# A change to a kernel

A Trainium2 kernel in raw Bass. Each change is traced through the code before it is run; then its result is given, and at the end why.

## The inputs

From the reference program:

~~~python
kernel_name = 'mk_flamingo_gated_d4_seqx_r4_63bc36'
~~~

The reference program's inputs, by name, type and shape:

~~~text
x: float32 [4, 1024, 256]
ctx_1024: float32 [4, 77, 256]
mask_BxSxS2_ik1: int32 [4, 1024, 77]
g_xattn: float32 [4]
g_ffn: float32 [4]
L0_xattn_Wq: float32 [256, 256]
L0_xattn_bq: float32 [256]
L0_xattn_Wk: float32 [256, 256]
L0_xattn_bk: float32 [256]
L0_xattn_Wv: float32 [256, 256]
L0_xattn_bv: float32 [256]
L0_xattn_Wo: float32 [256, 256]
L0_xattn_bo: float32 [256]
L0_ffn_prototypes: float32 [32, 256]
L0_ffn_B: float32 [32, 16, 256]
L0_ffn_A: float32 [32, 256, 16]
L0_ffn_bias: float32 [32, 256]
L0_ffn_temp: float32 []
L1_xattn_w_kv: float32 [256, 2048]
L1_xattn_w_q: float32 [256, 1024]
L1_xattn_w_out1: float32 [1024, 256]
L1_xattn_w_out2: float32 [256, 256]
L1_xattn_gamma: float32 [256]
L1_ffn_w_gate: float32 [1024, 256]
L1_ffn_w_up: float32 [1024, 256]
L1_ffn_w_down: float32 [256, 1024]
L2_xattn_Wk1: float32 [16, 256, 16]
L2_xattn_Wv1: float32 [16, 256, 16]
L2_xattn_Wq1: float32 [16, 256, 16]
L2_xattn_Wo1: float32 [256, 256]
L2_xattn_bo1: float32 [256]
L2_xattn_Wk2: float32 [16, 256, 16]
L2_xattn_Wv2: float32 [16, 256, 16]
L2_xattn_Wq2: float32 [16, 256, 16]
L2_xattn_Wo2: float32 [256, 256]
L2_xattn_bo2: float32 [256]
L2_xattn_Wf: float32 [256, 256]
L2_xattn_bf: float32 [256]
L2_xattn_g1: float32 [256]
L2_xattn_b1: float32 [256]
L2_xattn_g2: float32 [256]
L2_xattn_b2: float32 [256]
L2_xattn_g3: float32 [256]
L2_xattn_b3: float32 [256]
L2_ffn_router_indices: int32 [512, 2]
L2_ffn_routing_weights: float32 [512, 8]
L2_ffn_gate_up_proj: float32 [8, 256, 512]
L2_ffn_gate_up_proj_bias: float32 [8, 512]
L2_ffn_down_proj: float32 [8, 256, 256]
L2_ffn_down_proj_bias: float32 [8, 256]
L3_xattn_Wq: float32 [256, 256]
L3_xattn_bq: float32 [256]
L3_xattn_Wk: float32 [256, 256]
L3_xattn_bk: float32 [256]
L3_xattn_Wv: float32 [256, 256]
L3_xattn_bv: float32 [256]
L3_ffn_gate_kernel: float32 [256, 8]
L3_ffn_w0_kernel: float32 [8, 256, 512]
L3_ffn_w1_kernel: float32 [8, 256, 512]
L3_ffn_wo_kernel: float32 [8, 512, 256]
~~~

## The kernel

This version passes the check below. Parts that the changes do not touch are left out, as marked.

~~~python
from contextlib import ExitStack
import concourse.bass as bass
from concourse import mybir
import numpy as np
P = 128
D = 256
KD = D // P
B, S = 4, 1024
T = B * S // P
TB = S // P
CH = 4
CT = CH * P
NC = 77
H = 16
HH = 8
HK = HH * NC
BK = HK // 2
KCH = -(-HK // P)
KLAST = HK - (KCH - 1) * P
UN = 2 * CH
PBUF = 4
# ... lines 22 to 53 left out
class Chip:
    def __init__(self, nc, ctx):
        self.nc, self.ctx = nc, ctx
    def keep(self, name, shape, dt=F32):
        return self.ctx.enter_context(self.nc.sbuf_tensor(name, shape, dt))
# ... lines 59 to 78 left out
def wide(ap, shape):
    return ap.to_broadcast(shape)
# ... lines 81 to 118 left out
def fold_stage(chip, dram):
    nc, w = chip.nc, chip.w
    scale, gate = 0.125, chip.gates[:, 1:2]
    G, UNITS = T // CH, 2 * T
# ... lines 123 to 126 left out
    with ExitStack() as ctx:
        def sb(name, shape, dt=F32):
            return ctx.enter_context(nc.sbuf_tensor(f"L1_{name}", shape, dt))
        def sem(name):
            return ctx.enter_context(nc.semaphore(f"L1_{name}"))
        S_ps = [ctx.enter_context(nc.psum_tensor(f"L1_scores{i}", [P, 2, 512], F32)) for i in range(2)]
        T_ps = ctx.enter_context(nc.psum_tensor("L1_turned", [P, 1024], F32))
        R_ps = [ctx.enter_context(nc.psum_tensor(f"L1_ring{i}", [P, 512], F32)) for i in range(2)]
        xn, xT = sb("xn", [P, CH, D]), sb("xT", [P, 2, KD, CT])
        prob, probT = sb("prob", [P, PBUF, HK]), sb("probT", [P, 2, 2, KCH, CT])
        oT, res = sb("oT", [P, KD, CT]), sb("res", [P, CH, D])
        mx, sm, rc = sb("mx", [P, 2, HH]), sb("sm", [P, 4, HH]), sb("rc", [P, 4, HH])
# ... lines 139 to 144 left out
        values = sb("values", [P, B - 1, KD, 2 * KCH, P])
# ... lines 146 to 154 left out
        ring_full, ring_free = sem("ring_full"), sem("ring_free")
        s_full, shifted, exp_done, inv_done, p_done = sem("s_full"), sem("shifted"), sem("exp_done"), sem("inv_done"), sem("p_done")
# ... lines 157 to 182 left out
        FILL = ring_fills()
# ... lines 184 to 198 left out
        def _(pe):
# ... lines 200 to 230 left out
            def bank(fill):
                pe.wait_ge(ring_free, fill + 1)
                return R_ps[fill % 2]
            def turn_x(g):
                pe.wait_ge(xn_done, CH * (g + 1))
                for k in range(KD):
                    o = bank(FILL["x", g, k])
                    for i in range(CH):
                        mm = nc.tensor.transpose(o[:, i * P:(i + 1) * P], xn[:, i, k * P:(k + 1) * P], chip.ident[:])
                    mm.then_inc(ring_full, 1)
            def scores(U):
                g, u = divmod(U, UN)
                i, hf = u // 2, u % 2
# ... lines 244 to 251 left out
            def turn(U):
                pe.wait_ge(p_done, U + 1)
                pe.wait_ge(t_free, U + 1)
                for c in range(KCH):
                    mm = nc.tensor.transpose(T_ps[0:rows(c), c * P:(c + 1) * P], prob[:, U % PBUF, c * P:c * P + rows(c)], chip.ident[:])
                mm.then_inc(t_full, 1)
            def gather(g, k, part):
                b = batch_of(g)
                o = bank(FILL["o", g, k])
                for r in PARTS[part]:
                    hf, c = divmod(r, KCH)
# ... lines 263 to 268 left out
            def combine(g, i):
                if i == 0:
                    pe.wait_ge(ring_free, emptied("o", g, KD - 1))
                o = bank(FILL["c", g, i])
                for k in range(KD):
                    mm = nc.tensor.matmul(o[:, 0:D], oT[:, k, i * P:(i + 1) * P], w["L1_Wo"][:, k, :], start=(k == 0), stop=(k == KD - 1))
                mm.then_inc(ring_full, 1)
            def sum_weights():
                pe.wait_ge(abs_done, 3)
                o = bank(FILL["w",])
                nc.tensor.matmul(o[:, 0:3], chip.ones[:], rowsum[:], start=True, stop=True).then_inc(ring_full, 1)
# ... lines 280 to 338 left out
        def _(act):
            act.sem_inc(ring_free, 2)
            def filled(fill):
                act.wait_ge(ring_full, fill + 1)
                return R_ps[fill % 2]
            def copy(dst, src):
                nc.scalar.activation(dst, src, ACT.Copy).then_inc(taken[0], 1)
            def normalise(g, i):
                j = g % 2
                if i == 0:
                    act.wait_ge(rstd_done, g + 1)
                    if g:
                        act.wait_ge(ring_full, FILL["x", g - 1, KD - 1] + 1)
                nc.scalar.activation(xn[:, i, :], tile(g, i), ACT.Identity, bias=nb[:, j, i:i + 1], scale=rs[:, j, i:i + 1]).then_inc(xn_done, 1)
            def turn_x(g):
                for k in range(KD):
                    nc.scalar.activation(xT[:, g % 2, k, :], filled(FILL["x", g, k])[:], ACT.Copy).then_inc(ring_free, 1)
            def exp(U):
                act.wait_ge(shifted, U + 3)
                nc.scalar.activation(prob[:, U % PBUF, :], prob[:, U % PBUF, :], ACT.Exp, scale=scale).then_inc(exp_done, 1)
            def turn(U):
                g, u = divmod(U, UN)
                i, hf = u // 2, u % 2
                act.wait_ge(t_full, U + 1)
                nc.scalar.activation(probT[:, g % 2, hf, :, i * P:(i + 1) * P], T_ps[:, 0:KCH * P].rearrange("p (c t) -> p c t", t=P),
                                     ACT.Copy).then_inc(t_free, 1)
            def gather(g, k):
                nc.scalar.activation(oT[:, k, :], filled(FILL["o", g, k])[:], ACT.Relu).then_inc(ring_free, 1)
            def combine(g, i):
                o = filled(FILL["c", g, i])
                if g:
                    act.wait_ge(x_done, CH * (g - 1) + i + 1)
                nc.scalar.activation(res[:, i, :], o[:, 0:D], ACT.Copy).then_inc(ring_free, 1)
# ... lines 372 to 377 left out
            def sum_weights():
                o = filled(FILL["w",])
                nc.scalar.activation(sums[:], o[:, 0:3], ACT.Copy).then_inc(ring_free, 1)
# ... lines 381 to 413 left out
        def _(dve):
# ... lines 415 to 440 left out
            def unit(U):
                dve.wait_ge(s_full, U + 1)
# ... lines 443 to 445 left out
                if U >= PBUF:
                    dve.wait_ge(t_full, U - PBUF + 1)
                nc.vector.tensor_tensor(prob[:, U % PBUF, :].rearrange("p (a h k) -> p a h k", a=2, k=NC), s,
                                        wide(m.unsqueeze(3), [P, 2, 4, NC]), ALU.subtract).then_inc(shifted, 1)
            def total(U):
                dve.wait_ge(exp_done, U + 1)
                link(nc.vector.tensor_reduce(sm[:, U % 4, :], prob[:, U % PBUF, :].rearrange("p (h k) -> p h k", k=NC), AX.X, ALU.add))
                nc.vector.reciprocal(rc[:, U % 4, :], sm[:, U % 4, :]).then_inc(inv_done, 1)
# ... lines 454 to 472 left out
            dve.sem_inc(shifted, 2)
            for s in range(UNITS + 2 * UN):
                g, u = divmod(s, UN)
                if s < UNITS:
                    unit(s)
                if 1 <= s <= UNITS:
                    total(s - 1)
# ... lines 480 to 485 left out
                if 0 <= s - MEAN_AT - 1 < 9:
                    to_ternary(*divmod(s - MEAN_AT - 1, 3))
        @block.gpsimd
        def _(pool):
# ... lines 490 to 508 left out
            def divide(U):
                pool.wait_ge(inv_done, U + 1)
                p = prob[:, U % PBUF, :].rearrange("p (h k) -> p h k", k=NC)
                nc.gpsimd.tensor_tensor(p, p, wide(rc[:, U % 4, :].unsqueeze(2), [P, HH, NC]), ALU.mult).then_inc(p_done, 1)
# ... lines 513 to 519 left out
            for s in range(UNITS + 3 * UN):
                g, u = divmod(s, UN)
                if 0 <= s - 2 < UNITS:
                    divide(s - 2)
# ... lines 524 to 527 left out
                if 2 <= g <= G + 1 and u >= 5:
                    update(g - 2, u - 5)
                if g >= 3 and u == 0:
                    update(g - 3, 3)
LAG = 3
def attend_stage(chip, dram):
# ... lines 534 to 546 stand in the diff
        qT = sb("qT", [P, 2, KD, CT])
        kT, kblk = sb("kT", [P, 2, B * NC]), sb("kblk", [P, 2, 2, 4, NC])
        crep = chip.arena[:, 0:KD * B * 3 * NC].rearrange("p (k b n) -> p k b n", k=KD, b=B)
        vstrip = sb("vstrip", [P, B, 2, 256])
        prob, probT = sb("prob", [P, PBUF, HK]), sb("probT", [P, 2, 2, KCH, CT])
        oT, res = sb("oT", [P, 2, CT]), sb("res", [P, CH, D])
        mx, sm, rc = sb("mx", [P, 2, HH]), sb("sm", [P, 4, HH]), sb("rc", [P, 4, HH])
# ... lines 554 to 556 left out
        mask_i, maskb, identb = sb("mask_i", [P, TB, NC], I32), sb("maskb", [P, 2, TB, NC], BF16), sb("identb", [P, P], BF16)
# ... lines 558 to 561 left out
        ring_full, ring_free = sem("ring_full"), sem("ring_free")
        s_full, shifted, exp_done, inv_done, p_done = sem("s_full"), sem("shifted"), sem("exp_done"), sem("inv_done"), sem("p_done")
        t_full, t_free = sem("t_full"), sem("t_free")
        x_done = sem("x_done")
        dve_step, pool_step = sem("dve_step"), sem("pool_step")
        block = ctx.enter_context(nc.Block())
        AT, WIDTH, HEAD = (0, 32, 96, 160, 224), (32, 64, 64, 64, 32), (0, 0, 2, 4, 6)
# ... lines 569 to 583 stand in the diff
            return FILL[use] + 3
        @block.sync
        def _(sp):
            def mask(b):
                if b:
                    sp.wait_ge(masks_done, b)
# ... lines 590 to 600 left out
        def _(pe):
# ... lines 602 to 604 left out
            def bank(fill):
                pe.wait_ge(ring_free, fill + 1)
                return R_ps[fill % 2]
            def project():
                for m in range(2):
                    o = bank(FILL["k", m])
# ... lines 611 to 613 left out
                    mm.then_inc(ring_full, 1)
            def values(b):
                o = bank(FILL["v", b])[:].rearrange("p (f n) -> p f n", f=2)
                pe.wait_ge(rep_done, KD)
                wv = [w["L0_Wv"][:, k, :].rearrange("p (f n) -> p f n", f=2) for k in range(KD)]
                for c in range(KCH):
                    start = c * P % NC
                    for k in range(KD):
# ... lines 622 to 634 stand in the diff
                o = bank(FILL["q", g, m])
                for k in range(KD):
                    mm = nc.tensor.matmul(o[:], w["L0_Wq"][:, k, m * P:(m + 1) * P], xT[:, k, :], start=(k == 0), stop=(k == KD - 1))
# ... lines 638 to 657 stand in the diff
                for c in range(KCH):
                    mm = nc.tensor.transpose(T_ps[0:rows(c), c * P:(c + 1) * P], prob[:, U % PBUF, c * P:c * P + rows(c)], chip.ident[:])
                mm.then_inc(t_full, 1)
            def gather(g, m):
                b = g // 2
                o = bank(FILL["o", g, m])
                pe.wait_ge(t_free, 1 + UN * g + 7 + m)
                if m == 0 and g % 2 == 0:
                    pe.wait_ge(v_done, b + 1)
                for n, strips in enumerate(ROUNDS):
                    for c, j in strips:
                        at = AT[c] + 32 * j - 16 * HEAD[c]
                        mm = nc.tensor.matmul(o[32 * j:32 * j + 32, :], vstrip[0:rows(c), b, m, at:at + 32], probT[0:rows(c), g % 2, m, c, :],
                                              start=(n == 0), stop=(n == 1), skip_group_check=True)
                mm.then_inc(ring_full, 1)
            def combine(g, i):
                if i == 0:
                    pe.wait_ge(ring_free, emptied("o", g, 1))
                o = bank(FILL["c", g, i])
# ... lines 677 to 711 stand in the diff
            def filled(fill):
                act.wait_ge(ring_full, fill + 1)
                return R_ps[fill % 2]
            def project():
                for m in range(2):
                    o = filled(FILL["k", m])
# ... lines 718 to 731 stand in the diff
                i, hf = u // 2, u % 2
                act.wait_ge(t_full, U + 1)
                nc.scalar.activation(probT[:, g % 2, hf, :, i * P:(i + 1) * P], T_ps[:, 0:KCH * P].rearrange("p (c t) -> p c t", t=P),
                                     ACT.Copy).then_inc(t_free, 1)
            def gather(g, m):
                o = filled(FILL["o", g, m])
                nc.scalar.activation(oT[:, m, :], o[:], ACT.Identity, bias=chip.col("L0_xattn_bv")[:, m:m + 1]).then_inc(ring_free, 1)
            def combine(g, i):
                o = filled(FILL["c", g, i])
                if g:
                    act.wait_ge(x_done, CH * (g - 1) + i + 1)
                nc.scalar.activation(res[:, i, :], o[:, 0:D], ACT.Identity, scale=gate).then_inc(ring_free, 1)
            def normalise(g, i):
                j = g % 2
                if i == 0:
                    act.wait_ge(rstd_done, g + 1)
                    if g:
# ... lines 749 to 788 stand in the diff
            def link(ins):
                ins.then_inc(dve_step, 1)
                dve.wait_ge(dve_step, step.up())
            def stats(g, half):
                j = g % 2
# ... lines 794 to 801 left out
            def blocks(b):
                if b == 0:
                    dve.wait_ge(ring_free, emptied("k", 1))
                for m in range(2):
                    ins = nc.vector.tensor_tensor(kblk[:, b % 2, m], wide(kT[:, m, b * NC:(b + 1) * NC].unsqueeze(1), [P, 4, NC]),
                                                  wide(chip.headmask[:, HH + 2:HH + 6].unsqueeze(2), [P, 4, NC]), ALU.mult)
                ins.then_inc(blocks_done, 1)
            def masks(b):
                dve.wait_ge(mask_in, 16 * (b + 1))
# ... lines 811 to 823 stand in the diff
                nc.vector.reciprocal(rc[:, U % 4, :], sm[:, U % 4, :]).then_inc(inv_done, 1)
            dve.wait_ge(chip.loaded, N_LOADED)
            for g in range(2):
# ... lines 827 to 841 stand in the diff
                    if u < 2:
                        stats(g + 2, u)
                if g + 2 < G and u == 4:
                    if g % 2:
# ... lines 846 to 851 stand in the diff
            def link(ins):
                ins.then_inc(pool_step, 1)
                pool.wait_ge(pool_step, step.up())
            def rstd(g):
                j = g % 2
# ... lines 857 to 862 left out
            def values(b):
                v = vstrip[:, b].rearrange("p f (h d) -> p f h d", d=16)
                pool.wait_ge(ring_free, emptied("v", b))
                nc.gpsimd.tensor_tensor(v, v, wide(chip.headmask[:, HH + 6:HH + 22].unsqueeze(1).unsqueeze(3), [P, 2, 16, 16]), ALU.mult
                                        ).then_inc(v_done, 1)
            def divide(U):
                pool.wait_ge(inv_done, U + 1)
                nc.gpsimd.tensor_tensor(prob[:, U % PBUF, :].rearrange("p (h k) -> p h k", k=NC),
                                        prob[:, U % PBUF, :].rearrange("p (h k) -> p h k", k=NC),
                                        wide(rc[:, U % 4, :].unsqueeze(2), [P, HH, NC]), ALU.mult).then_inc(p_done, 1)
# ... lines 873 to 877 left out
            def replicate():
                for k in range(KD):
                    nc.gpsimd.tensor_copy(crep[:, k].rearrange("p b (j n) -> p b j n", n=NC),
                                          wide(chip.ctxT[:, k, :].rearrange("p (b n) -> p b n", n=NC).unsqueeze(2), [P, B, 3, NC])).then_inc(rep_done, 1)
            nc.gpsimd.tensor_copy(identb[:], chip.ident[:]).then_inc(identb_done, 1)
            pool.wait_ge(chip.loaded, N_LOADED)
            replicate()
            link(nc.gpsimd.tensor_scalar(gvec[:], chip.vec("L0_xattn_bo"), 1.0, gate, ALU.mult, ALU.mult))
            rstd(0)
            rstd(1)
# ... lines 888 to 895 stand in the diff
                    values(g // 2 + 1)
                if 1 <= g <= G and u == 7:
                    update(g - 1, 0)
                if g >= 2 and u < 3:
                    update(g - 2, u + 1)
def cross_stage(chip, dram):
# ... lines 902 to 904 left out
    G, UNITS = T // CH, 2 * T
    LAST = UNITS + 5 * UN
    HERE = G - 2
    with ExitStack() as ctx:
        def sb(name, shape, dt=F32):
            return ctx.enter_context(nc.sbuf_tensor(f"L2_{name}", shape, dt))
        def sem(name):
            return ctx.enter_context(nc.semaphore(f"L2_{name}"))
        S_ps = [ctx.enter_context(nc.psum_tensor(f"L2_scores{i}", [P, 2, 512], F32)) for i in range(2)]
        T_ps = ctx.enter_context(nc.psum_tensor("L2_turned", [P, 1024], F32))
        R_ps = [ctx.enter_context(nc.psum_tensor(f"L2_ring{i}", [P, 512], F32)) for i in range(2)]
        xn, xT = sb("xn", [P, CH, D]), sb("xT", [P, KD, CT])
        qT = sb("qT", [P, 2, KD, CT])
        kT, kblk = sb("kT", [P, 2, B * NC]), sb("kblk", [P, 2, 2, 4, NC])
        vstrip = sb("vstrip", [P, B, 2, 256])
        prob, probT = sb("prob", [P, PBUF, HK]), sb("probT", [P, 2, 2, KCH, CT])
        oT = sb("oT", [P, 2, CT])
        mx, sm, rc = sb("mx", [P, 2, HH]), sb("sm", [P, 4, HH]), sb("rc", [P, 4, HH])
# ... lines 923 to 942 left out
        xn_done, ring_full, ring_free = sem("xn_done"), sem("ring_full"), sem("ring_free")
        s_full, shifted, exp_done, inv_done, p_done = sem("s_full"), sem("shifted"), sem("exp_done"), sem("inv_done"), sem("p_done")
# ... lines 945 to 959 left out
        def ring_uses(g, u):
            uses = []
            if g + 1 < G:
                uses += {0: [("x", g + 1, dh) for dh in range(KD)], 1: [("q", g + 1, 0)], 2: [("q", g + 1, 1)]}.get(u, [])
            if 1 <= g <= G:
                uses += {3: [("o", g - 1, 0)], 4: [("o", g - 1, 1)], 5: [("c", g - 1, 0)], 6: [("c", g - 1, 1)]}.get(u, [])
            if 3 <= g < G + 3:
                uses += {0: [("n", g - 3, dh) for dh in range(KD)], 1: [("f", g - 3, 0)], 2: [("f", g - 3, 1)], 5: [("f", g - 3, 2)], 6: [("f", g - 3, 3)]}.get(u, [])
            if g == 0:
                uses += {3: [("t", dh) for dh in range(KD)], 4: [("e", 0)], 5: [("e", 1)], 6: [("v", 0)]}.get(u, [])
            if u == 7 and g % 2 and g // 2 + 1 < B:
                uses += [("v", g // 2 + 1)]
            return uses
        def ring_fills():
            order = [("x", 0, dh) for dh in range(KD)] + [("k", 0), ("k", 1), ("b",)] + [("q", 0, m) for m in range(2)]
            for s in range(LAST):
                order += ring_uses(*divmod(s, UN))
            return {use: at for at, use in enumerate(order)}
        FILL = ring_fills()
# ... lines 979 to 981 left out
        def _(sp):
            def rows_in(g):
                if g >= 2:
                    sp.wait_ge(ring_full, FILL["x", g - 1, 1] + 1)
# ... lines 986 to 989 left out
                sp.dma_start(xn[:], dram["a"][:, g * CH:(g + 1) * CH, :]).then_inc(xn_done, 16)
# ... lines 991 to 1004 left out
        def _(pe):
            for name in WEIGHTS["L2"]:
                pe.wait_ge(chip.w_in[name], 16)
            def bank(*use):
                pe.wait_ge(ring_free, FILL[use] + 1)
                return R_ps[FILL[use] % 2]
            def project():
                for m in range(2):
# ... lines 1013 to 1016 left out
                    mm.then_inc(ring_full, 1)
            def values(b):
# ... lines 1019 to 1026 left out
                mm.then_inc(ring_full, 1)
            def turn_x(g, dh):
# ... lines 1029 to 1036 left out
                mm.then_inc(ring_full, 1)
            def query(g, m):
# ... lines 1039 to 1043 left out
                mm.then_inc(ring_full, 1)
            def bias():
# ... lines 1046 to 1049 left out
                mm.then_inc(ring_full, 1)
            def scores(U):
                g, u = divmod(U, UN)
                i, hf, b = u // 2, u % 2, g // 2
# ... lines 1054 to 1057 left out
                pe.wait_ge(shifted, U + 1)
# ... lines 1059 to 1061 left out
                mm.then_inc(s_full, 1)
            def turn(U):
                pe.wait_ge(p_done, U + 1)
                pe.wait_ge(t_free, U + 1)
                for ch in range(KCH):
                    mm = nc.tensor.transpose(T_ps[0:rows(ch), ch * P:(ch + 1) * P], prob[:, U % PBUF, ch * P:ch * P + rows(ch)], chip.ident[:])
                mm.then_inc(t_full, 1)
            def gather(g, m):
                b = g // 2
                o = bank("o", g, m)
                pe.wait_ge(t_free, 1 + UN * g + 7 + m)
# ... lines 1073 to 1079 left out
                mm.then_inc(ring_full, 1)
            def combine(g, half):
# ... lines 1082 to 1090 left out
                mm.then_inc(ring_full, 1)
            def turn_n(p, dh):
# ... lines 1093 to 1096 left out
                mm.then_inc(ring_full, 1)
            def forward(p, i):
# ... lines 1099 to 1105 left out
                mm.then_inc(ring_full, 1)
            def turn_tail(dh):
# ... lines 1108 to 1110 left out
                mm.then_inc(ring_full, 1)
            def finish_tail(m):
# ... lines 1113 to 1119 left out
                mm.then_inc(ring_full, 1)
            piece = {"x": turn_x, "q": query, "o": gather, "c": combine, "n": turn_n, "f": forward, "v": values, "t": turn_tail, "e": finish_tail}
# ... lines 1122 to 1135 left out
        def _(act):
            act.sem_inc(ring_free, 2)
            def filled(*use):
                act.wait_ge(ring_full, FILL[use] + 1)
                return R_ps[FILL[use] % 2]
            def project():
                for m in range(2):
                    nc.scalar.activation(kT[:, m, :], filled("k", m)[:, 0:B * NC], ACT.Copy).then_inc(ring_free, 1)
            def values(b):
                nc.scalar.activation(vstrip[:, b].rearrange("p f n -> p (f n)"), filled("v", b)[:], ACT.Copy).then_inc(ring_free, 1)
            def turn_x(g, dh):
                nc.scalar.activation(xT[:, dh, :], filled("x", g, dh)[:], ACT.Copy).then_inc(ring_free, 1)
            def query(g, m):
                nc.scalar.activation(qT[:, g % 2, m, :], filled("q", g, m)[:], ACT.Copy).then_inc(ring_free, 1)
            def gather(g, m):
                nc.scalar.activation(oT[:, m, :], filled("o", g, m)[:], ACT.Copy).then_inc(ring_free, 1)
            def combine(g, half):
                o = filled("c", g, half)
                if g >= 2:
                    act.wait_ge(n_done, CH * (g - 1))
                nc.scalar.activation(r[:, g % 2, 2 * half:2 * half + 2, :].rearrange("p i d -> p (i d)"), o[:], ACT.Relu, scale=2.0).then_inc(ring_free, 1)
# ... lines 1157 to 1166 left out
            def exp(U):
                act.wait_ge(shifted, U + 3)
                nc.scalar.activation(prob[:, U % PBUF, :], prob[:, U % PBUF, :], ACT.Exp, scale=scale).then_inc(exp_done, 1)
            def turn(U):
                g, u = divmod(U, UN)
                i, hf = u // 2, u % 2
# ... lines 1173 to 1177 left out
            def normalise(p, i):
# ... lines 1179 to 1196 left out
            piece = {"x": turn_x, "q": query, "o": gather, "c": combine, "n": turn_n, "f": forward, "v": values, "t": turn_tail, "e": finish_tail}
# ... lines 1198 to 1217 left out
        def _(dve):
# ... lines 1219 to 1229 left out
            def unit(U):
# ... lines 1231 to 1238 left out
            def total(U):
                dve.wait_ge(exp_done, U + 1)
                link(nc.vector.tensor_reduce(sm[:, U % 4, :], prob[:, U % PBUF, :].rearrange("p (h k) -> p h k", k=NC), AX.X, ALU.add))
                nc.vector.reciprocal(rc[:, U % 4, :], sm[:, U % 4, :]).then_inc(inv_done, 1)
# ... lines 1243 to 1343 left out
        def _(pool):
# ... lines 1345 to 1358 left out
            def values(b):
                v = vstrip[:, b].rearrange("p f (h d) -> p f h d", d=16)
                pool.wait_ge(ring_free, emptied("v", b))
                nc.gpsimd.tensor_tensor(v, v, wide(chip.headmask[:, HH + 6:HH + 22].unsqueeze(1).unsqueeze(3), [P, 2, 16, 16]), ALU.mult
                                        ).then_inc(v_done, 1)
            def divide(U):
                pool.wait_ge(inv_done, U + 1)
                nc.gpsimd.tensor_tensor(prob[:, U % PBUF, :].rearrange("p (h k) -> p h k", k=NC),
                                        prob[:, U % PBUF, :].rearrange("p (h k) -> p h k", k=NC),
                                        wide(rc[:, U % 4, :].unsqueeze(2), [P, HH, NC]), ALU.mult).then_inc(p_done, 1)
# ... lines 1369 to 1439 left out
    order = order or range(len(phases))
# ... lines 1441 to 1463 left out
        self.order = list(order or range(len(per)))
# ... lines 1465 to 1477 left out
def experts_stage(chip, dram):
# ... lines 1479 to 1482 left out
    with ExitStack() as ctx:
        def sb(name, shape, dt=F32):
            return ctx.enter_context(nc.sbuf_tensor(f"L0F_{name}", shape, dt))
        def sem(name):
            return ctx.enter_context(nc.semaphore(f"L0F_{name}"))
        def ps(name, shape):
            return ctx.enter_context(nc.psum_tensor(f"L0F_{name}", shape, F32))
# ... lines 1490 to 1493 left out
        xn, xT = sb("xn", [P, 2, D]), sb("xT", [P, 2, KD, P])
# ... lines 1495 to 1500 left out
        G, Gb = sb("G", [P, 2, NE]), sb("Gb", [P, 2, NE])
# ... lines 1502 to 1511 left out
        def _(pe):
# ... lines 1513 to 1518 left out
            def turn_x(t, p):
                pe.wait_ge(s["xn_done"], t + 1)
                pe.wait_ge(s["xT_free"], t + 1)
                for k in range(KD):
                    mm = nc.tensor.transpose(xT_ps[:, k * P:(k + 1) * P], xn[:, p, k * P:(k + 1) * P], chip.ident[:])
                mm.then_inc(s["xT_full"], 1)
# ... lines 1525 to 1580 left out
        def _(dve):
# ... lines 1582 to 1600 left out
            def normalise(t, p):
                dve.wait_ge(s["rstd_done"], t + 1)
                nc.vector.tensor_scalar(xn[:, p, :], tile_of(chip, t), mv[:, p, 0:1], rs[:, p:p + 1],
                                        ALU.subtract, ALU.mult).then_inc(s["xn_done"], 1)
# ... lines 1605 to 1666 left out
def ternary_stage(chip, dram):
# ... lines 1668 to 1679 left out
    with ExitStack() as ctx:
        def sb(name, shape, dt=F32):
            return ctx.enter_context(nc.sbuf_tensor(f"L1F_{name}", shape, dt))
        def ps(name, shape, dt=F32):
            return ctx.enter_context(nc.psum_tensor(f"L1F_{name}", shape, dt))
# ... lines 1685 to 1687 left out
        xn, xq, xT = sb("xn", [P, 8, D]), sb("xq", [P, 2, D]), sb("xT", [P, 4, KD, P], BF16)
# ... lines 1689 to 1709 left out
        def _(pe):
            def turn_x(t):
# ... lines 1712 to 1858 left out
def front_stage(chip, dram, a):
    nc, w = chip.nc, chip.w
    G, E = T // CH, 8
# ... lines 1862 to 1872 left out
    with ExitStack() as ctx:
        def sb(name, shape, dt=F32):
            return ctx.enter_context(nc.sbuf_tensor(f"L3_{name}", shape, dt))
        def ps(name):
            return ctx.enter_context(nc.psum_tensor(f"L3_{name}", [P, 512], F32))
        def sem(name):
            return ctx.enter_context(nc.semaphore(f"L3_{name}"))
# ... lines 1880 to 1888 left out
        xT = sb("xT", [P, 6, CT])
        pr = sb("pr", [P, 2, CH, NC])
        mx, nmx, sm, rc, rcg = sb("mx", [P, 2, CH]), sb("nmx", [P, 2, CH]), sb("sm", [P, 2, CH]), sb("rc", [P, CH]), sb("rcg", [P, 2, CH])
# ... lines 1892 to 1908 left out
        t_full, t_copied, s_full, max_done, exp_done = sem("t_full"), sem("t_copied"), sem("s_full"), sem("max_done"), sem("exp_done")
# ... lines 1910 to 1976 left out
        def _(pe):
# ... lines 1978 to 2028 left out
            def piece(i, n):
# ... lines 2030 to 2065 left out
            def turn(which, g, k):
# ... lines 2067 to 2098 left out
            def values(g, half):
# ... lines 2100 to 2147 left out
        def _(act):
# ... lines 2149 to 2157 left out
            def exp(g):
# ... lines 2159 to 2184 left out
            def piece(i, n):
# ... lines 2186 to 2192 left out
            def normalise(g):
# ... lines 2194 to 2227 left out
        def _(dve):
# ... lines 2229 to 2319 left out
            def piece(i, n):
# ... lines 2321 to 2392 left out
        def _(pool):
# ... lines 2394 to 2407 left out
            def normalise(g):
# ... lines 2409 to 2432 left out
def self_stage(chip, dram):
# ... lines 2434 to 2441 left out
    STEPS = [(0, kt) for kt in range(TB // 2)] + [(1, kt) for kt in range(TB)]
# ... lines 2443 to 2464 left out
    with ExitStack() as ctx:
        def sb(name, shape, dt=F32):
            return ctx.enter_context(nc.sbuf_tensor(f"L2S_{name}", shape, dt))
        def ps(name, shape, dt=F32):
            return ctx.enter_context(nc.psum_tensor(f"L2S_{name}", shape, dt))
# ... lines 2470 to 2475 left out
        xn = sb("xn", [P, TB, D])
        xT = sb("xT", [P, KD, S])
# ... lines 2478 to 2487 left out
        cmask, identb = sb("cmask", [P, P], BF16), sb("identb", [P, P], BF16)
        mx = sb("mx", [P, 2, 2, 4, 4])
# ... lines 2490 to 2507 left out
        def self_walk(first, more, begin=nothing, unit=nothing, peak=nothing, turn_max=nothing, values=nothing, copy_out=nothing, turn_out=nothing,
                      norm_stats=nothing, rstd=nothing, norm=nothing, turn_x=nothing, project=nothing, make_v=nothing,
                      turn_a=nothing, finish=nothing, keep=nothing, rstd_y=nothing, norm_y=nothing, scale=nothing, add_shift=nothing,
                      end_turn=nothing, end_finish=nothing):
# ... lines 2512 to 2573 left out
        def last_walk(values=nothing, copy_out=nothing, turn_out=nothing, spread=nothing):
# ... lines 2575 to 2599 left out
        def uses_of_r(first, more):
            uses = []
            self_walk(first, more, turn_max=lambda q, half: uses.append(("m", q, half)), turn_out=lambda q, c: uses.append(("o", q, c)),
                      turn_x=lambda n: uses.append(("x", n)), project=lambda n, half: uses.append(("p", n)) if half else None,
# ... lines 2604 to 2740 left out
        def _(pe):
# ... lines 2742 to 2765 left out
            def prologue():
                def turn_x(c):
                    pe.wait_ge(s["xn_done"], 4 * c + 4)
                    for dh in range(KD):
                        for i in range(4 * c, 4 * c + 4):
                            mm = nc.tensor.transpose(s_ps[dh][:, i * P:(i + 1) * P], xn[:, i, dh * P:(dh + 1) * P], chip.ident[:])
                        mm.then_inc(s["pre_full"], 1)
# ... lines 2773 to 2804 left out
            def batch(b, first, more):
# ... lines 2806 to 2815 left out
                def unit(q, st, j):
# ... lines 2817 to 2827 left out
                def turn_x(n):
# ... lines 2829 to 2917 left out
            def epilogue():
                r = Uses(B - 1, False, False)
                def values(q, st):
                    value_products(B - 1, q, st)
# ... lines 2922 to 2928 left out
        def _(act):
# ... lines 2930 to 2941 left out
            def prologue():
                nc.scalar.activation(k6[KR:MR].rearrange("p a h s -> p (a h s)"), wide(chip.neghalf[KR:MR, 0:1], [MR - KR, 8 * S]), ACT.Copy,
                                     scale=0.0, bias=1.0).then_inc(s["k_ones"], 1)
                def turn_x(c):
                    for f in range(2):
                        act.wait_ge(s["pre_full"], 2 * c + f + 1)
                        copy(xT[:, f, c * 512:(c + 1) * 512], s_ps[f][:, c * 512:(c + 1) * 512], "act_pre")
# ... lines 2949 to 2962 left out
            def batch(b, first, more):
# ... lines 2964 to 2966 left out
                def unit(q, st, j):
                    act.wait_ge(s["t_full"], 4 * NS * QUADS * b + 4 * (NS * q + st) + j + 1)
                    if j == 0:
                        act.wait_ge(s["pv_done"], NS * QUADS * b + NS * q + st + NS - 1)
                    lo = low(st)
                    nc.scalar.activation(pT[:, st % SLOTS, j, lo:512], t_ps[j % 2][:, lo:512], ACT.Exp, scale=SK).then_inc(s["exp_done"], 1)
# ... lines 2973 to 2978 left out
                def turn_x(n):
                    half, dh = n // KD, n % KD
                    act.wait_ge(s["r_full"], r.full(("x", n)))
                    copy(xT[:, dh, half * 512:(half + 1) * 512], r_ps[:], "r_act")
# ... lines 2983 to 3251 left out
def mixture_stage(chip, dram):
    nc = chip.nc
    E, F = 8, 512
# ... lines 3255 to 3258 left out
    with ExitStack() as outer, ExitStack() as routing:
        def keep(name, shape, dt=F32):
            return outer.enter_context(nc.sbuf_tensor(f"L3F_{name}", shape, dt))
# ... lines 3262 to 3264 left out
        before, ranked, tri = keep("before", [P, P]), keep("before_b", [P, P], BF16), keep("tri_b", [P, 2, T + 1, E], BF16)
# ... lines 3266 to 3308 left out
        top, is_top, ranked, first, hot = sb("top", [P, 2, T]), sb("is_top", [P, T, E]), sb("ranked", [P, T, E]), sb("first", [P, 2, T]), sb("hot", [P, 2, T, E])
        rest, both, counts = sb("rest", [P, T, E]), sb("both", [P, TE], BF16), sb("counts", [P, 2, P], BF16)
# ... lines 3311 to 3340 left out
            nc.tensor.matmul(c_ps[:, 0:TE], a["before"][:], both[:], start=False, stop=True, skip_group_check=True).then_inc(s["placed"], 1)
# ... lines 3342 to 3450 left out
        xb, xT, y = sb("xb", [P, AHEAD, D]), sb("xT", [P, 2, KD, P]), sb("y", [P, AHEAD, D])
# ... lines 3452 to 3485 left out
            def turn_x(j, q):
                pe.wait_ge(loaded[q % AHEAD], (j - q) * (32 // AHEAD) + 32 * (q // AHEAD) + 32)
                pe.wait_ge(s["xT_free"], j + 1)
                for k in range(KD):
                    mm = nc.tensor.transpose(xT_ps[:, k * P:(k + 1) * P], xb[:, q % AHEAD, k * P:(k + 1) * P], chip.ident[:])
                mm.then_inc(s["xT_full"], 1)
# ... lines 3492 to 3562 left out
    ctx = ExitStack()
    with ctx:
        chip = Chip(nc, ctx)
        chip.x = chip.keep("x_sb", [P, T * D])
        chip.ident = chip.keep("ident", [P, P])
        chip.ones = chip.keep("ones", [P, P])
        chip.neghalf = chip.keep("neghalf", [P, 32])
        chip.half = chip.keep("half", [P, 32])
        chip.iota = chip.keep("iota", [P, 32])
        chip.gates = chip.keep("gates", [P, 2 * B])
        chip.vecs = chip.keep("vecs", [P, len(VEC) * D])
        chip.cols = chip.keep("cols", [P, 2 * len(COL)])
        chip.ctxT = chip.keep("ctxT_sb", [P, KD, B * NC])
        chip.headmask = chip.keep("headmask_sb", [P, OWN + 16 + 8])
        chip.tail = chip.keep("tail", [P, TB, 2])
        chip.loaded = ctx.enter_context(nc.semaphore("loaded"))
        chip.followed = ctx.enter_context(nc.semaphore("followed"))
        chip.arena = chip.keep("weights", [P, ARENA])
        chip.ROUND = 1.5 * 2.0 ** 23
        chip.wmean = chip.keep("wmean", [P, 3])
        bf16 = lambda start, n: chip.arena[:, start:start + n // 2].bitcast(BF16)
        gate, up, low, high = bf16(TERN_AT, 2048), bf16(TERN_HIGH, 2048), bf16(TERN_AT + 1024, 1024), bf16(TERN_HIGH + 1024, 1024)
        chip.tern = {"gate": gate.rearrange("p (k n) -> p k n", k=KD), "up": up.rearrange("p (k n) -> p k n", k=KD),
                     "down": [half[:, k * D:(k + 1) * D] for half in (low, high) for k in range(4)]}
        chip.tern_parts = {"gate": [(gate, 0)], "up": [(up, 0)], "down": [(low, 0), (high, 1024)]}
        chip.w, chip.w_in = {}, {}
# ... lines 3589 to 3595 left out
        chip.queued = {n: ctx.enter_context(nc.semaphore(n)) for n in ["first_rows", "mrow_in", "mrow_high", "k_first", "k_rest", "k_written", "k_loaded0", "k_loaded1", "experts_in"] + [f"scattered{q}" for q in range(8)] + [f"gathered{q}" for q in range(8)]}
        chip.settled = {str(e.engine): ctx.enter_context(nc.semaphore(f"settled{i}")) for i, e in enumerate((nc.vector, nc.gpsimd, nc.scalar, nc.sync, nc.tensor))}
# ... lines 3598 to 3693 left out
~~~

## The check

Each version is built for the chip and then run in the instruction-level simulator with its race detector on. The run must end, and the outputs must be finite and agree with the reference within bounds. A version can fail by a data race, a semaphore race, a deadlock, NaN or inf, wrong values, a read of memory that it has not written, or a refusal by the build. The simulator fills memory that was never written with NaN and refuses most reads of bytes that still belong to an earlier tile.

## Change 1, to the kernel above

~~~diff
--- before.py
+++ after.py
@@ -534,13 +534,15 @@
     nc, w = chip.nc, chip.w
     scale, gate = 0.25, chip.gates[:, 0:1]
     G, UNITS = T // CH, 2 * T
+    STEPS = UNITS + UN + 2
     BIG = -1e30
+    ROW_GROUPS, WIDE = 4, 2 * NC
     with ExitStack() as ctx:
         def sb(name, shape, dt=F32):
             return ctx.enter_context(nc.sbuf_tensor(f"L0_{name}", shape, dt))
         def sem(name):
             return ctx.enter_context(nc.semaphore(f"L0_{name}"))
-        S_ps = [ctx.enter_context(nc.psum_tensor(f"L0_scores{i}", [P, 2, 512], F32)) for i in range(2)]
+        S_ps = ctx.enter_context(nc.psum_tensor("L0_scores", [P, ROW_GROUPS, 512], F32))
         T_ps = ctx.enter_context(nc.psum_tensor("L0_turned", [P, 1024], F32))
         R_ps = [ctx.enter_context(nc.psum_tensor(f"L0_ring{i}", [P, 512], F32)) for i in range(2)]
         xn, xT = sb("xn", [P, CH, D]), sb("xT", [P, KD, CT])
@@ -569,15 +571,21 @@
         ROUNDS = (((0, 0), (1, 1), (2, 2), (3, 3)), ((1, 0), (2, 1), (3, 2), (4, 3)))
         def rows(c):
             return P if c < KCH - 1 else KLAST
+        def ring_uses(g, u):
+            uses = []
+            if u == 1 and 2 <= g <= G + 1:
+                uses += [("c", g - 2, 3)]
+            if g + 1 < G:
+                uses += {0: [("x", g + 1, dh) for dh in range(KD)], 1: [("q", g + 1, 0)], 3: [("q", g + 1, 1)]}.get(u, [])
+            if 1 <= g <= G:
+                uses += {2: [("o", g - 1, 0)], 4: [("o", g - 1, 1)], 5: [("c", g - 1, 0)], 6: [("c", g - 1, 1)], 7: [("c", g - 1, 2)]}.get(u, [])
+            if u == 7 and g % 2 == 0 and g // 2 + 1 < B:
+                uses += [("v", g // 2 + 1)]
+            return uses
         def ring_fills():
             order = [("k", 0), ("k", 1), ("v", 0)] + [("x", 0, dh) for dh in range(KD)] + [("q", 0, m) for m in range(2)]
-            for g in range(G + 1):
-                if g + 1 < G:
-                    order += [("x", g + 1, dh) for dh in range(KD)] + [("q", g + 1, m) for m in range(2)]
-                if g >= 1:
-                    order += [("o", g - 1, m) for m in range(2)] + [("c", g - 1, i) for i in range(CH)]
-                if g % 2 == 0 and g // 2 + 1 < B:
-                    order += [("v", g // 2 + 1)]
+            for s in range(STEPS):
+                order += ring_uses(*divmod(s, UN))
             return {use: n for n, use in enumerate(order)}
         FILL = ring_fills()
         def emptied(*use):
@@ -622,13 +630,12 @@
                         mm = nc.tensor.matmul(o[:, :, AT[c]:AT[c] + WIDTH[c]], crep[:, k, b, start:start + P],
                                               wv[k][:, :, HEAD[c] * 16:HEAD[c] * 16 + WIDTH[c]], start=(k == 0), stop=(k == KD - 1))
                 mm.then_inc(ring_full, 1)
-            def turn_x(g):
+            def turn_x(g, dh):
                 pe.wait_ge(xn_done, CH * (g + 1))
-                for dh in range(KD):
-                    o = bank(FILL["x", g, dh])
-                    for i in range(CH):
-                        mm = nc.tensor.transpose(o[:, i * P:(i + 1) * P], xn[:, i, dh * P:(dh + 1) * P], chip.ident[:])
-                    mm.then_inc(ring_full, 1)
+                o = bank(FILL["x", g, dh])
+                for i in range(CH):
+                    mm = nc.tensor.transpose(o[:, i * P:(i + 1) * P], xn[:, i, dh * P:(dh + 1) * P], chip.ident[:])
+                mm.then_inc(ring_full, 1)
             def query(g, m):
                 if m == 0:
                     pe.wait_ge(ring_free, emptied("x", g, 1))
@@ -638,20 +645,23 @@
                 mm.then_inc(ring_full, 1)
             def scores(U):
                 g, u = divmod(U, UN)
-                i, hf, b = u // 2, u % 2, g // 2
+                i, b = u // 2, g // 2
                 if u == 0:
                     pe.wait_ge(ring_free, emptied("q", g, 1))
                     if g % 2 == 0:
                         pe.wait_ge(blocks_done, b + 1)
                         pe.wait_ge(masks_done, b + 1)
-                pe.wait_ge(shifted, U + 1)
-                for a in range(2):
-                    nc.tensor.matmul(S_ps[U % 2][:, a, 0:BK], identb[:], wide(maskb[:, b % 2, g % 2 * CH + i, :].unsqueeze(1), [P, 4, NC]),
-                                     start=True, stop=False)
-                for a in range(2):
-                    mm = nc.tensor.matmul(S_ps[U % 2][:, a, 0:BK], qT[64 * a:64 * a + 64, g % 2, hf, i * P:(i + 1) * P],
-                                          kblk[64 * a:64 * a + 64, b % 2, hf, :, :].rearrange("p h k -> p (h k)"), start=False, stop=True)
-                mm.then_inc(s_full, 1)
+                if U:
+                    pe.wait_ge(shifted, U)
+                for j in range(ROW_GROUPS):
+                    nc.tensor.matmul(S_ps[:, j, 0:2 * WIDE], identb[:], wide(maskb[:, b % 2, g % 2 * CH + i, :].unsqueeze(1), [P, 4, NC]),
+                                     start=True, stop=False, skip_group_check=True)
+                for hf in range(2):
+                    for j in range(ROW_GROUPS):
+                        mm = nc.tensor.matmul(S_ps[:, j, hf * WIDE:(hf + 1) * WIDE], qT[32 * j:32 * j + 32, g % 2, hf, i * P:(i + 1) * P],
+                                              kblk[32 * j:32 * j + 32, b % 2, hf, 2 * (j % 2):2 * (j % 2) + 2, :].rearrange("p h k -> p (h k)"),
+                                              start=False, stop=True, skip_group_check=True)
+                    mm.then_inc(s_full, 1)
             def turn(U):
                 pe.wait_ge(p_done, U + 1)
                 pe.wait_ge(t_free, U + 1)
@@ -677,35 +687,31 @@
                 for k in range(KD):
                     mm = nc.tensor.matmul(o[:, 0:D], oT[:, k, i * P:(i + 1) * P], w["L0_Wo"][:, k, :], start=(k == 0), stop=(k == KD - 1))
                 mm.then_inc(ring_full, 1)
+            piece = {"x": turn_x, "q": query, "o": gather, "c": combine, "v": values}
             pe.wait_ge(identb_done, 1)
             project()
             values(0)
-            turn_x(0)
+            turn_x(0, 0)
+            turn_x(0, 1)
             query(0, 0)
             query(0, 1)
-            for s in range(UNITS + UN):
+            for s in range(0, STEPS, 2):
                 g, u = divmod(s, UN)
+                first = ring_uses(g, u)
                 if s < UNITS:
                     scores(s)
-                if g + 1 < G:
-                    if u == 0:
-                        turn_x(g + 1)
-                    if u in (1, 2):
-                        query(g + 1, u - 1)
-                if g >= 1:
-                    if u in (3, 4):
-                        gather(g - 1, u - 3)
-                    if u == 5:
-                        combine(g - 1, 0)
-                    if u == 6:
-                        combine(g - 1, 1)
-                        combine(g - 1, 2)
-                    if u == 7:
-                        combine(g - 1, 3)
-                if u == 7 and g % 2 == 0 and g // 2 + 1 < B:
-                    values(g // 2 + 1)
-                if 0 <= s - LAG < UNITS:
-                    turn(s - LAG)
+                if u in (2, 4):
+                    for use in first:
+                        piece[use[0]](*use[1:])
+                if 0 <= s - 2 < UNITS:
+                    turn(s - 2)
+                if u not in (2, 4):
+                    for use in first:
+                        piece[use[0]](*use[1:])
+                if 0 <= s - 2 < UNITS:
+                    turn(s - 1)
+                for use in ring_uses(g, u + 1):
+                    piece[use[0]](*use[1:])
         @block.scalar
         def _(act):
             act.sem_inc(ring_free, 2)
@@ -718,14 +724,13 @@
                     nc.scalar.activation(kT[:, m, :], o[:, 0:B * NC], ACT.Identity, bias=chip.col("L0_xattn_bk")[:, m:m + 1]).then_inc(ring_free, 1)
             def values(b):
                 nc.scalar.activation(vstrip[:, b].rearrange("p f n -> p (f n)"), filled(FILL["v", b])[:], ACT.Copy).then_inc(ring_free, 1)
-            def turn_x(g):
-                for dh in range(KD):
-                    nc.scalar.activation(xT[:, dh, :], filled(FILL["x", g, dh])[:], ACT.Copy).then_inc(ring_free, 1)
+            def turn_x(g, dh):
+                nc.scalar.activation(xT[:, dh, :], filled(FILL["x", g, dh])[:], ACT.Copy).then_inc(ring_free, 1)
             def query(g, m):
                 o = filled(FILL["q", g, m])
                 nc.scalar.activation(qT[:, g % 2, m, :], o[:], ACT.Identity, bias=chip.col("L0_xattn_bq")[:, m:m + 1]).then_inc(ring_free, 1)
             def exp(U):
-                act.wait_ge(shifted, U + 3)
+                act.wait_ge(shifted, U + 1)
                 nc.scalar.activation(prob[:, U % PBUF, :], prob[:, U % PBUF, :], ACT.Exp, scale=scale).then_inc(exp_done, 1)
             def turn(U):
                 g, u = divmod(U, UN)
@@ -749,40 +754,45 @@
                         act.wait_ge(ring_full, FILL["x", g - 1, 1] + 1)
                 nc.scalar.activation(xn[:, i, :], chip.x[:, (CH * g + i) * D:(CH * g + i + 1) * D], ACT.Identity, bias=nb[:, j, i:i + 1],
                                      scale=rs[:, j, i:i + 1]).then_inc(xn_done, 1)
+            piece = {"x": turn_x, "q": query, "o": gather, "c": combine, "v": values}
             project()
             values(0)
             for i in range(CH):
                 normalise(0, i)
-            turn_x(0)
+            turn_x(0, 0)
+            turn_x(0, 1)
             for i in range(CH):
                 normalise(1, i)
             query(0, 0)
             query(0, 1)
-            for s in range(UNITS + UN):
+            for s in range(0, STEPS, 2):
                 g, u = divmod(s, UN)
+                first = ring_uses(g, u)
+                if u in (2, 4):
+                    if s < UNITS:
+                        exp(s)
+                    for use in first:
+                        piece[use[0]](*use[1:])
+                    if 0 <= s - 2 < UNITS:
+                        turn(s - 2)
+                else:
+                    if 0 <= s - 2 < UNITS:
+                        turn(s - 2)
+                    for use in first[:1]:
+                        piece[use[0]](*use[1:])
+                    if s < UNITS:
+                        exp(s)
+                    for use in first[1:]:
+                        piece[use[0]](*use[1:])
                 if 0 <= s - 2 < UNITS:
-                    exp(s - 2)
-                if g + 1 < G:
-                    if u == 0:
-                        turn_x(g + 1)
-                    if u in (1, 2):
-                        query(g + 1, u - 1)
-                if g >= 1:
-                    if u in (3, 4):
-                        gather(g - 1, u - 3)
-                    if u == 5:
-                        combine(g - 1, 0)
-                    if u == 6:
-                        combine(g - 1, 1)
-                        combine(g - 1, 2)
-                    if u == 7:
-                        combine(g - 1, 3)
-                if u == 7 and g % 2 == 0 and g // 2 + 1 < B:
-                    values(g // 2 + 1)
-                if g + 2 < G and 3 <= u <= 6:
-                    normalise(g + 2, u - 3)
-                if 0 <= s - LAG < UNITS:
-                    turn(s - LAG)
+                    turn(s - 1)
+                if s < UNITS:
+                    exp(s + 1)
+                for use in ring_uses(g, u + 1):
+                    piece[use[0]](*use[1:])
+                for v in (u, u + 1):
+                    if g + 2 < G and 3 <= v <= 6:
+                        normalise(g + 2, v - 3)
         @block.vector
         def _(dve):
             step = Count(dve_step)
@@ -811,13 +821,13 @@
                 nc.vector.tensor_scalar(maskb[:, b % 2], mask_i[:], 0.0, BIG, ALU.is_equal, ALU.mult).then_inc(masks_done, 1)
             def unit(U):
                 dve.wait_ge(s_full, U + 1)
-                s = S_ps[U % 2][:, :, 0:BK].rearrange("p a (h k) -> p a h k", k=NC)
-                m = mx[:, U % 2, :].rearrange("p (a h) -> p a h", a=2)
+                s = S_ps[:, :, U % 2 * WIDE:(U % 2 + 1) * WIDE].rearrange("p j (h k) -> p j h k", k=NC)
+                m = mx[:, U % 2, :].rearrange("p (j h) -> p j h", j=ROW_GROUPS)
                 link(nc.vector.tensor_reduce(m, s, AX.X, ALU.max))
                 if U >= PBUF:
                     dve.wait_ge(t_full, U - PBUF + 1)
-                nc.vector.tensor_tensor(prob[:, U % PBUF, :].rearrange("p (a h k) -> p a h k", a=2, k=NC), s,
-                                        wide(m.unsqueeze(3), [P, 2, 4, NC]), ALU.subtract).then_inc(shifted, 1)
+                nc.vector.tensor_tensor(prob[:, U % PBUF, :].rearrange("p (j h k) -> p j h k", j=ROW_GROUPS, k=NC), s,
+                                        wide(m.unsqueeze(3), [P, ROW_GROUPS, 2, NC]), ALU.subtract).then_inc(shifted, 1)
             def total(U):
                 dve.wait_ge(exp_done, U + 1)
                 link(nc.vector.tensor_reduce(sm[:, U % 4, :], prob[:, U % PBUF, :].rearrange("p (h k) -> p h k", k=NC), AX.X, ALU.add))
@@ -827,15 +837,9 @@
                 stats(g, 0)
                 stats(g, 1)
             blocks(0)
-            dve.sem_inc(shifted, 2)
             nc.vector.memset(T_ps[96:P, (KCH - 1) * P:KCH * P], 0.0).then_inc(t_free, 1)
             masks(0)
-            for s in range(UNITS + 1):
-                g, u = divmod(s, UN)
-                if s < UNITS:
-                    unit(s)
-                if s >= 1:
-                    total(s - 1)
+            def others(g, u):
                 if g + 2 < G:
                     if g == 0 and u == 0:
                         dve.wait_ge(chip.followed, N_FOLLOWED)
@@ -846,6 +850,14 @@
                         blocks((g + 1) // 2)
                     else:
                         masks(g // 2 + 1)
+            for s in range(0, UNITS, 2):
+                g, u = divmod(s, UN)
+                unit(s)
+                unit(s + 1)
+                others(g, u)
+                total(s)
+                others(g, u + 1)
+                total(s + 1)
         @block.gpsimd
         def _(pool):
             step = Count(pool_step)
@@ -888,8 +900,9 @@
             values(0)
             for s in range(UNITS + UN + 4):
                 g, u = divmod(s, UN)
-                if 0 <= s - 2 < UNITS:
+                if s % 2 == 0 and 0 <= s - 2 < UNITS:
                     divide(s - 2)
+                    divide(s - 1)
                 if g + 2 < G and u == 2:
                     rstd(g + 2)
                 if u == 0 and g % 2 and g // 2 + 1 < B:
~~~

### Trace

1. Hunks in order.
 - Allocation: `S_ps` becomes one tensor `[P, 4, 512]`. New names are `STEPS`, `ROW_GROUPS`, `WIDE` = 154.
 - `ring_uses`/`ring_fills`: a new order for the two `R_ps` banks, and so for `ring_full`/`ring_free`.
 - PE `turn_x(g, dh)`: one half per call.
 - PE `scores`: handles two units per call, with four 32-row groups, one bank each. The `shifted` wait is changed, and `s_full` is raised once per `hf`.
 - PE loop: step 2, reordered turns and ring pieces.
 - ACT: `turn_x` split, `exp` waits `shifted` U+1, loop in pairs.
 - DVE `unit`: reads a column half of all four banks. The initial `sem_inc(shifted, 2)` goes. Loop in pairs, with `others`.
 - Pool: two divides on even steps.

2. Space. The old `S_ps` was two tensors of 2 × 2 KiB per partition, four banks. The new one is 4 × 2 KiB, also four banks. With `T_ps` (two) and `R_ps` (two) the total is eight, as before. Each `j` covers 512 fp32, exactly one bank, and 308 of its columns are used.

3. Are the heads right? The old code gave 64 partitions four heads of 16, and `kblk` held four masked copies per 64-group. Rows `32 * j` to `32 * j + 32` hold heads 2j and 2j+1, which inside the 64-group are columns `2 * (j % 2)` and the next. `unit` reads `p j (h k)`, so its head index is 2j + h, and `prob` keeps its order of 4 × 2 × 77 = 616 columns. The values agree.

4. Accumulation. The mask matmul writes columns 0:308 of bank j with `start=True`, setting the written bits there. Both `hf` products then come with `start=False` on 154 columns each, so they add. No second start falls in the bank before both products are in. Row tile j writes bank j only, so no two row tiles share a bank.

5. Reuse of `S_ps`. Call `scores(2)` waits `shifted` >= 2, which is raised by the subtracts of units 0 and 1, the last readers. `scores(62)` waits for 62. With the preset of 2 removed, `exp(U)` at U+1 means exactly unit U. The counts hold.

6. Ring order. T = 32, G = 8, UNITS = 64, STEPS = 74. FILL walks s = 0..73; PE and ACT walk even s to 72, taking `ring_uses(g, u)` and then `ring_uses(g, u + 1)`. At s = 73, g = 9, u = 1 gives `("c", 7, 3)`, the last combine. ACT's split into `first[:1]` and `first[1:]` keeps the order. Both engines follow FILL.

7. Can the pair loops deadlock? First trip: PE runs `scores(0)`, DVE does units 0 and 1, ACT `exp(0)`, then `exp(1)` after the x pieces; DVE then totals both. Middle trip s = 18 (g = 2, u = 2): PE issues `scores(18)` and `gather(1, 0)`, which needs `t_free` 1 + 8 + 7 = 16, that is, turns through unit 14. PE issued `turn(14)` and `turn(15)` at s = 16, and ACT copied both there. ACT meanwhile does `exp(18)`, the gather copy, `turn(16)`, `turn(17)` and `exp(19)`. DVE `unit(18)` needs `t_full` 15, given at s = 16; `unit(19)` needs 16, also given. Pool divides 16 and 17 on `inv_done` from totals issued before unit 18. Last trip s = 72 has no scores and no turns, only the closing ring piece. No cycle shows.

8. Delayed combine. `combine(g, 3)` now falls at group g+2, u = 1. Pool's `update(g, 3)` falls at group g+2, u = 2. ACT has issued `exp` of that group's units 0 and 1 before the combine, so Pool's divides at u = 2 can finish. The bodies of `update` are left out. `oT[:, 0]` is rewritten by ACT only after `ring_full` counts the following gather, which PE runs after the old combine; PE matmuls complete in program order.

9. Slots. `prob[U % 4]` is rewritten by `unit(U + 4)` after `t_full` U+1, so after exp, total, divide and turn of U. `rc` and `sm` with four slots are covered by the same wait, because `total(U + 4)` comes later on DVE than `unit(U + 4)`. `mx` has two slots and is rewritten two units later, behind linked reduces on DVE. `probT` and `xn` keep their waits.

10. Is reading one half safe while the other is being written? In `scores`, `mm.then_inc(s_full, 1)` stands inside `for hf in range(2)`. For U = 0, after the four `hf` = 0 products, `s_full` is 1. PE then goes on at once, with no wait, to `S_ps[:, j, hf * WIDE:(hf + 1) * WIDE]` with `hf` = 1, columns 154:308 of banks 0 to 3, all 128 partitions.

11. DVE's `dve.wait_ge(s_full, U + 1)` with U = 0 passes at that same value. Its `tensor_reduce` reads `S_ps[:, :, 0:154]`, which are columns of the same four banks on the same partitions. No semaphore orders that reduce against the four `hf` = 1 matmuls; only `s_full` 2 marks their end, and unit 0 does not wait for it. The bytes are disjoint, but the Trainium skill's PSUM page states that two engines on one bank and quadrant in the same cycle collide even at disjoint columns, and that guarding must go by bank. The old code raised `s_full` once, after both banks, and alternated bank pairs, so PE and DVE never met there.

12. Is the overlap real? The PE products follow back to back just as the semaphore releases DVE, and DVE sweeps bank 0 through bank 3 as PE does. `unit(1)` is safe, since PE waits for `shifted` 2 before the next masks. The exposure recurs for every even unit, 32 times.

13. Weighing. Waits, slot reuse, ring order and arithmetic close on the printed lines. What stands is the `hf` = 1 matmul writes against unit 0's read in banks 0 to 3, met at the first pair. The forecast is a PSUM bank conflict reported as a data race. The remaining doubt is whether the detector judges by bank or by bytes; judged by bytes, the version would run through.

Verdict before the run: it fails with a data race (chance of passing: 27 in 100).

### Result

The version failed with a data race.

~~~text
PsumBankConflict: PSUM bank conflict (core 0): DVE READ(L0_scores) and the earlier PE WRITE(L0_scores) both use PSUM bank 0, partitions 0-31, and nothing orders them: the earlier instruction is PE instruction #35 and engine DVE is only synchronized with PE instructions through #34.
Prior Instruction I-181 :  PE Matmult out=[dt.float32@L0_scores_set+154:[[2048, 128], [1, 154]]] in=[dt.float32@L0_kblk_set+308:[[1232, 32], [1, 154]], dt.float32@L0_qT_set+512:[[2048, 32], [1, 128]]] start_tensor_calc=False stop_tensor_calc=True tile_size=(32, 128) tile_position=(0, 0) 
Current Instruction I-2022 : DVE TensorReduce wait:S[L0_s_full]>=1 out=[dt.float32@L0_mx_set:[[16, 128], [1, 8]]] in=[dt.float32@L0_scores_set:[[2048, 128], [512, 4], [77, 2], [1, 77]]] op=AluOpType.max axis=AxisListType.X  update:S[L0_dve_step]++1
~~~

## Trying a fix

Steps 10 and 11 found this. PE #35, the first `hf` = 1 product (`L0_scores_set+154`), follows the `s_full` increment of #34, the last `hf` = 0 product; DVE's `S[L0_s_full]>=1` covers only #34. Both units of a pair must await the pair's second increment.

~~~diff
--- before.py
+++ after.py
@@ -821,5 +821,5 @@
                 nc.vector.tensor_scalar(maskb[:, b % 2], mask_i[:], 0.0, BIG, ALU.is_equal, ALU.mult).then_inc(masks_done, 1)
             def unit(U):
-                dve.wait_ge(s_full, U + 1)
+                dve.wait_ge(s_full, U // 2 * 2 + 2)
                 s = S_ps[:, :, U % 2 * WIDE:(U % 2 + 1) * WIDE].rearrange("p j (h k) -> p j h k", k=NC)
                 m = mx[:, U % 2, :].rearrange("p (j h) -> p j h", j=ROW_GROUPS)
~~~

Both units now wait for 2, 4, up to 64, so all eight products precede either read. PE needs nothing from DVE between its two increments, so no cycle arises, and the next masks still wait for both subtracts through `shifted`. No space or total changes. The remaining risk is a second fault hidden by this early stop, in the reordered ring, the delayed combine or the left-out body of `update`. Chance of passing: 85 in 100.

The patched version passed the check.

The pass confirms that with `U // 2 * 2 + 2` both units of a pair read after the last `hf` = 1 product, and that no second fault shows in the simulator; the patched version was not run on a chip. The patch cures the fault. It gives up only the early start of each even unit, an overlap in the same banks.

## Why change 1 failed

The deciding rule, bank × quadrant rather than address, is in both the message and the Trainium skill's PSUM page. That page reports an error and wrong reads for such overlap, so a chip would likely be harmed too (not run). Before the change, `s_full` rose once per unit, after its last product, and the next unit's products went to the other bank pair.

The trace in hindsight. The forecast was right, and steps 10 and 11 decided it. Recounted and holding: G = 8, STEPS = 74 with the last piece `("c", 7, 3)`, `gather(1, 0)` waiting for 16 (one preset plus 15 turns), and 32 even units. The result settles step 13's doubt: for two engines in PSUM, the detector judges by bank and partitions, not by bytes. The patched version's pass supports steps 6 to 9 in the simulator only. Step 8 leaves `update` unread, and the `probT` and `xn` remark in step 9 quotes no line. The trace named no second fault.

To carry over. When two units are packed into column halves of the same PSUM banks, check that a semaphore orders the reader of the first half against every matmul into those banks × quadrants, either the read after the matmul or the matmul after the read, since disjoint columns do not separate two engines.
